# Second-part DMA semaphores, Pool start-up zero fills, and the PSUM home and schedule of the one-hot value transposes

A Trainium2 kernel in raw Bass, reviewed for correctness before it was run.

## The reference

~~~python
import numpy as np
import jax
import jax.numpy as jnp
def _softmax(x, axis=-1):
    return jax.nn.softmax(x, axis=axis)
def _gelu(x):
    return jax.nn.gelu(x, approximate=True)
def _silu(x):
    return jax.nn.silu(x)
def _sigmoid(x):
    return jax.nn.sigmoid(x)
def _layernorm(x, axis=-1, eps=1e-05):
    m = jnp.mean(x, axis=axis, keepdims=True)
    v = jnp.var(x, axis=axis, keepdims=True)
    return (x - m) / jnp.sqrt(v + eps)
def _scatter_add(tgt, idx, src, axis=0):
    return tgt.at[idx].add(src)
def _segment_sum(src, seg, n):
    return jax.ops.segment_sum(src, seg, n)
kernel_name = 'mk_seq_postln_d2_jaxref_r8_0f54eb'
def setup_inputs(seed: int=0):
    np.random.seed(seed)
    _w = jnp.asarray
    def _L0_attn_setup():
        import jax, jax.numpy as jnp
        import numpy as np
        B, L = (2, 128)
        D_MODEL, D_CKV, D_CQ = (128, 32, 64)
        N_HEAD, D_HEAD, D_ROPE = (8, 64, 32)
        N_IDX_HEAD = 4
        K_TS, LW = (96, 64)
        ROPE_BASE = 10000.0
        def _pope(x, angles):
            cos, sin = (jnp.cos(angles), jnp.sin(angles))
            mu1, mu2 = jnp.split(jax.nn.softplus(x), 2, axis=-1)
            return jnp.concatenate([mu1 * cos - mu2 * sin, mu1 * sin + mu2 * cos], axis=-1)
        def _forward(x, W_dkv, W_uk, W_uv, W_dq, W_uq, W_qr, W_kr, W_out, idx_wq, idx_wk, idx_w, raw_delta):
            B_, L_, _ = x.shape
            c_kv = x @ W_dkv
            q_i = (x @ idx_wq).reshape(B_, L_, N_IDX_HEAD, D_HEAD)
            k_i = x @ idx_wk
            s_i = jax.nn.relu(jnp.einsum('bthd,bsd->bths', q_i, k_i))
            I = jnp.einsum('bths,h->bts', s_i, idx_w)
            qpos = jnp.arange(L_)[:, None]
            kpos = jnp.arange(L_)[None, :]
            local = (kpos >= qpos - LW + 1) & (kpos <= qpos)
            causal = kpos > qpos
            I = jnp.where(local[None], jnp.inf, I)
            I = jnp.where(causal[None], -jnp.inf, I)
            kk = min(K_TS, L_)
            _, idx = jax.lax.top_k(I, kk)
            bi = jnp.arange(B_)[:, None, None]
            key_c = (c_kv @ W_uk)[bi, idx].reshape(B_, L_, kk, N_HEAD, D_HEAD)
            value = (c_kv @ W_uv)[bi, idx].reshape(B_, L_, kk, N_HEAD, D_HEAD)
            c_q = x @ W_dq
            query_c = (c_q @ W_uq).reshape(B_, L_, N_HEAD, D_HEAD)
            half = D_ROPE // 2
            theta = 1.0 / ROPE_BASE ** (2.0 * jnp.arange(half, dtype=jnp.float32) / D_ROPE)
            delta = -2.0 * jnp.pi * jax.nn.sigmoid(raw_delta)
            angles_q = jnp.arange(L_, dtype=jnp.float32)[:, None] * theta[None, :] + delta
            query_r = _pope((c_q @ W_qr).reshape(B_, L_, N_HEAD, D_ROPE), angles_q[None, :, None, :])
            kr_sel = (x @ W_kr)[bi, idx]
            angles_k = jnp.arange(kk, dtype=jnp.float32)[:, None] * theta[None, :] + delta
            key_r = _pope(kr_sel, angles_k[None, None, :, :])
            scale = (D_HEAD + D_ROPE) ** (-0.5)
            q_c = query_c.transpose(0, 2, 1, 3)
            q_r = query_r.transpose(0, 2, 1, 3)
            k_c = key_c.transpose(0, 3, 1, 2, 4)
            v = value.transpose(0, 3, 1, 2, 4)
            scores = (jnp.einsum('bhld,bhlkd->bhlk', q_c, k_c) + jnp.einsum('bhld,blkd->bhlk', q_r, key_r)) * scale
            attn = jax.nn.softmax(scores.astype(jnp.float32), axis=-1).astype(v.dtype)
            out = jnp.einsum('bhlk,bhlkd->bhld', attn, v)
            out = out.transpose(0, 2, 1, 3).reshape(B_, L_, N_HEAD * D_HEAD)
            return out @ W_out
        key = jax.random.key(seed)
        ks = jax.random.split(key, 14)
        def w(k, shape, fan_in):
            return jax.random.normal(k, shape, dtype=jnp.float32) * fan_in ** (-0.5)
        return {'x': jax.random.normal(ks[0], (B, L, D_MODEL), dtype=jnp.float32), 'W_dkv': w(ks[1], (D_MODEL, D_CKV), D_MODEL), 'W_uk': w(ks[2], (D_CKV, N_HEAD * D_HEAD), D_CKV), 'W_uv': w(ks[3], (D_CKV, N_HEAD * D_HEAD), D_CKV), 'W_dq': w(ks[4], (D_MODEL, D_CQ), D_MODEL), 'W_uq': w(ks[5], (D_CQ, N_HEAD * D_HEAD), D_CQ), 'W_qr': w(ks[6], (D_CQ, N_HEAD * D_ROPE), D_CQ), 'W_kr': w(ks[7], (D_MODEL, D_ROPE), D_MODEL), 'W_out': w(ks[8], (N_HEAD * D_HEAD, D_MODEL), N_HEAD * D_HEAD), 'idx_wq': w(ks[9], (D_MODEL, N_IDX_HEAD * D_HEAD), D_MODEL), 'idx_wk': w(ks[10], (D_MODEL, D_HEAD), D_MODEL), 'idx_w': jnp.ones((N_IDX_HEAD,), dtype=jnp.float32), 'raw_delta': jax.random.normal(ks[11], (D_ROPE // 2,), dtype=jnp.float32) * 0.1}
    _L0_attn_in = _L0_attn_setup()
    def _L0_ffn_setup():
        import math
        import jax, jax.numpy as jnp
        import numpy as np
        CAPACITY_FACTOR = 1.25
        key = jax.random.key(seed)
        ks = jax.random.split(key, 5)
        B, S, H, F, E = (4, 512, 128, 128, 32)
        scale_in = 1.0 / math.sqrt(H)
        scale_mid = 1.0 / math.sqrt(F)
        return {'x': jax.random.normal(ks[0], (B, S, H), dtype=jnp.float32), 'w_router': jax.random.normal(ks[1], (H, E), dtype=jnp.float32) * scale_in, 'w_gate': jax.random.normal(ks[2], (E, H, F), dtype=jnp.float32) * scale_in, 'w_up': jax.random.normal(ks[3], (E, H, F), dtype=jnp.float32) * scale_in, 'w_down': jax.random.normal(ks[4], (E, F, H), dtype=jnp.float32) * scale_mid}
    _L0_ffn_in = _L0_ffn_setup()
    def _L1_attn_setup():
        import jax, jax.numpy as jnp
        import numpy as np
        SHIFTS = (-32, -16, -4, -1, 1, 4, 16, 32)
        LN_EPS = 1e-05
        key = jax.random.key(seed)
        k_x, k_g, k_v, k_gm, k_bt = jax.random.split(key, 5)
        B, L, D = (4, 512, 128)
        n = len(SHIFTS) + 1
        scale = 1.0 / np.sqrt(D)
        x = jax.random.normal(k_x, (B, L, D), dtype=jnp.float32)
        gate_W = jax.random.normal(k_g, (n * D, D), dtype=jnp.float32) * scale
        value_W = jax.random.normal(k_v, (D, D), dtype=jnp.float32) * scale
        gamma = jnp.ones((D,), dtype=jnp.float32)
        beta = jnp.zeros((D,), dtype=jnp.float32)
        return {'x': x, 'gate_W': gate_W, 'value_W': value_W, 'gamma': gamma, 'beta': beta}
    _L1_attn_in = _L1_attn_setup()
    def _L1_ffn_setup():
        import jax, jax.numpy as jnp
        import numpy as np
        B, T, D = (2, 256, 128)
        E, K, H = (8, 2, 88)
        SH = 88 * 2
        EPS = 1e-20
        STD = 0.02
        key = jax.random.key(seed)
        ks = jax.random.split(key, 8)
        return {'x': jax.random.normal(ks[0], (B, T, D), jnp.float32), 'Wg': jax.random.normal(ks[1], (E, D), jnp.float32) * STD, 'W1': jax.random.normal(ks[2], (E, D, H), jnp.float32) * STD, 'W3': jax.random.normal(ks[3], (E, D, H), jnp.float32) * STD, 'W2': jax.random.normal(ks[4], (E, H, D), jnp.float32) * STD, 'Ws1': jax.random.normal(ks[5], (D, SH), jnp.float32) * STD, 'Ws3': jax.random.normal(ks[6], (D, SH), jnp.float32) * STD, 'Ws2': jax.random.normal(ks[7], (SH, D), jnp.float32) * STD}
    _L1_ffn_in = _L1_ffn_setup()
    _d = {'L0_attn_x': _L0_attn_in['x'], 'L0_attn_W_dkv': _L0_attn_in['W_dkv'], 'L0_attn_W_uk': _L0_attn_in['W_uk'], 'L0_attn_W_uv': _L0_attn_in['W_uv'], 'L0_attn_W_dq': _L0_attn_in['W_dq'], 'L0_attn_W_uq': _L0_attn_in['W_uq'], 'L0_attn_W_qr': _L0_attn_in['W_qr'], 'L0_attn_W_kr': _L0_attn_in['W_kr'], 'L0_attn_W_out': _L0_attn_in['W_out'], 'L0_attn_idx_wq': _L0_attn_in['idx_wq'], 'L0_attn_idx_wk': _L0_attn_in['idx_wk'], 'L0_attn_idx_w': _L0_attn_in['idx_w'], 'L0_attn_raw_delta': _L0_attn_in['raw_delta'], 'L0_ffn_w_router': _L0_ffn_in['w_router'], 'L0_ffn_w_gate': _L0_ffn_in['w_gate'], 'L0_ffn_w_up': _L0_ffn_in['w_up'], 'L0_ffn_w_down': _L0_ffn_in['w_down'], 'L1_attn_gate_W': _L1_attn_in['gate_W'], 'L1_attn_value_W': _L1_attn_in['value_W'], 'L1_attn_gamma': _L1_attn_in['gamma'], 'L1_attn_beta': _L1_attn_in['beta'], 'L1_ffn_Wg': _L1_ffn_in['Wg'], 'L1_ffn_W1': _L1_ffn_in['W1'], 'L1_ffn_W3': _L1_ffn_in['W3'], 'L1_ffn_W2': _L1_ffn_in['W2'], 'L1_ffn_Ws1': _L1_ffn_in['Ws1'], 'L1_ffn_Ws3': _L1_ffn_in['Ws3'], 'L1_ffn_Ws2': _L1_ffn_in['Ws2']}
    _x0 = _d['L0_attn_x']
    _d['L0_attn_x'] = jax.random.normal(jax.random.fold_in(jax.random.key(seed), 1), (1, 2048, 128), dtype=_x0.dtype)
    del _x0
    return _d
def reference(L0_attn_x, L0_attn_W_dkv, L0_attn_W_uk, L0_attn_W_uv, L0_attn_W_dq, L0_attn_W_uq, L0_attn_W_qr, L0_attn_W_kr, L0_attn_W_out, L0_attn_idx_wq, L0_attn_idx_wk, L0_attn_idx_w, L0_attn_raw_delta, L0_ffn_w_router, L0_ffn_w_gate, L0_ffn_w_up, L0_ffn_w_down, L1_attn_gate_W, L1_attn_value_W, L1_attn_gamma, L1_attn_beta, L1_ffn_Wg, L1_ffn_W1, L1_ffn_W3, L1_ffn_W2, L1_ffn_Ws1, L1_ffn_Ws3, L1_ffn_Ws2):
    def _L0_attn_ref(x, W_dkv, W_uk, W_uv, W_dq, W_uq, W_qr, W_kr, W_out, idx_wq, idx_wk, idx_w, raw_delta):
        import jax, jax.numpy as jnp
        import numpy as np
        B, L = (2, 128)
        D_MODEL, D_CKV, D_CQ = (128, 32, 64)
        N_HEAD, D_HEAD, D_ROPE = (8, 64, 32)
        N_IDX_HEAD = 4
        K_TS, LW = (96, 64)
        ROPE_BASE = 10000.0
        def _pope(x, angles):
            cos, sin = (jnp.cos(angles), jnp.sin(angles))
            mu1, mu2 = jnp.split(jax.nn.softplus(x), 2, axis=-1)
            return jnp.concatenate([mu1 * cos - mu2 * sin, mu1 * sin + mu2 * cos], axis=-1)
        def _forward(x, W_dkv, W_uk, W_uv, W_dq, W_uq, W_qr, W_kr, W_out, idx_wq, idx_wk, idx_w, raw_delta):
            B_, L_, _ = x.shape
            c_kv = x @ W_dkv
            q_i = (x @ idx_wq).reshape(B_, L_, N_IDX_HEAD, D_HEAD)
            k_i = x @ idx_wk
            s_i = jax.nn.relu(jnp.einsum('bthd,bsd->bths', q_i, k_i))
            I = jnp.einsum('bths,h->bts', s_i, idx_w)
            qpos = jnp.arange(L_)[:, None]
            kpos = jnp.arange(L_)[None, :]
            local = (kpos >= qpos - LW + 1) & (kpos <= qpos)
            causal = kpos > qpos
            I = jnp.where(local[None], jnp.inf, I)
            I = jnp.where(causal[None], -jnp.inf, I)
            kk = min(K_TS, L_)
            _, idx = jax.lax.top_k(I, kk)
            bi = jnp.arange(B_)[:, None, None]
            key_c = (c_kv @ W_uk)[bi, idx].reshape(B_, L_, kk, N_HEAD, D_HEAD)
            value = (c_kv @ W_uv)[bi, idx].reshape(B_, L_, kk, N_HEAD, D_HEAD)
            c_q = x @ W_dq
            query_c = (c_q @ W_uq).reshape(B_, L_, N_HEAD, D_HEAD)
            half = D_ROPE // 2
            theta = 1.0 / ROPE_BASE ** (2.0 * jnp.arange(half, dtype=jnp.float32) / D_ROPE)
            delta = -2.0 * jnp.pi * jax.nn.sigmoid(raw_delta)
            angles_q = jnp.arange(L_, dtype=jnp.float32)[:, None] * theta[None, :] + delta
            query_r = _pope((c_q @ W_qr).reshape(B_, L_, N_HEAD, D_ROPE), angles_q[None, :, None, :])
            kr_sel = (x @ W_kr)[bi, idx]
            angles_k = jnp.arange(kk, dtype=jnp.float32)[:, None] * theta[None, :] + delta
            key_r = _pope(kr_sel, angles_k[None, None, :, :])
            scale = (D_HEAD + D_ROPE) ** (-0.5)
            q_c = query_c.transpose(0, 2, 1, 3)
            q_r = query_r.transpose(0, 2, 1, 3)
            k_c = key_c.transpose(0, 3, 1, 2, 4)
            v = value.transpose(0, 3, 1, 2, 4)
            scores = (jnp.einsum('bhld,bhlkd->bhlk', q_c, k_c) + jnp.einsum('bhld,blkd->bhlk', q_r, key_r)) * scale
            attn = jax.nn.softmax(scores.astype(jnp.float32), axis=-1).astype(v.dtype)
            out = jnp.einsum('bhlk,bhlkd->bhld', attn, v)
            out = out.transpose(0, 2, 1, 3).reshape(B_, L_, N_HEAD * D_HEAD)
            return out @ W_out
        return _forward(x, W_dkv, W_uk, W_uv, W_dq, W_uq, W_qr, W_kr, W_out, idx_wq, idx_wk, idx_w, raw_delta)
    def _L0_ffn_ref(x, w_router, w_gate, w_up, w_down):
        import math
        import jax, jax.numpy as jnp
        import numpy as np
        CAPACITY_FACTOR = 1.25
        B, S, H = x.shape
        E = w_gate.shape[0]
        T = B * S
        C = int(math.ceil(CAPACITY_FACTOR * T / E))
        xt = x.reshape(T, H)
        logits = xt @ w_router
        probs = jax.nn.softmax(logits, axis=-1)
        top1 = jnp.argmax(probs, axis=-1)
        gate = jnp.take_along_axis(probs, top1[:, None], axis=1)[:, 0]
        onehot = jax.nn.one_hot(top1, E, dtype=jnp.int32)
        pos = jnp.cumsum(onehot, axis=0)[jnp.arange(T), top1] - 1
        accepted = pos < C
        slot = jnp.where(accepted, top1 * C + pos, E * C)
        buf = jnp.zeros((E * C + 1, H), dtype=x.dtype).at[slot].set(xt)
        buf = buf[:E * C].reshape(E, C, H)
        g = jnp.einsum('ech,ehf->ecf', buf, w_gate)
        u = jnp.einsum('ech,ehf->ecf', buf, w_up)
        y = jnp.einsum('ecf,efh->ech', jax.nn.silu(g) * u, w_down)
        out_tok = y.reshape(E * C, H)[jnp.clip(slot, 0, E * C - 1)]
        out_tok = jnp.where(accepted[:, None], out_tok * gate[:, None], 0.0)
        return (xt + out_tok).reshape(B, S, H)
    def _L1_attn_ref(x, gate_W, value_W, gamma, beta):
        import jax, jax.numpy as jnp
        import numpy as np
        SHIFTS = (-32, -16, -4, -1, 1, 4, 16, 32)
        LN_EPS = 1e-05
        B, L, D = x.shape
        n = len(SHIFTS) + 1
        v = jnp.einsum('bld,ed->ble', x, value_W)
        stacked = jnp.stack([v] + [jnp.roll(v, -s, axis=1) for s in SHIFTS], axis=2)
        gates = jax.nn.sigmoid(jnp.einsum('bld,ed->ble', x, gate_W))
        gates = gates.reshape(B, L, n, D)
        out = jnp.sum(stacked * gates, axis=2)
        mu = jnp.mean(out, axis=-1, keepdims=True)
        var = jnp.mean(jnp.square(out - mu), axis=-1, keepdims=True)
        return (out - mu) * jax.lax.rsqrt(var + LN_EPS) * gamma + beta
    def _L1_ffn_ref(x, Wg, W1, W3, W2, Ws1, Ws3, Ws2):
        import jax, jax.numpy as jnp
        import numpy as np
        B, T, D = (2, 256, 128)
        E, K, H = (8, 2, 88)
        SH = 88 * 2
        EPS = 1e-20
        STD = 0.02
        b, t, d = x.shape
        n = b * t
        xf = x.reshape(n, d)
        gates = jax.nn.softmax(xf @ Wg.T, axis=-1)
        top_v, top_i = jax.lax.top_k(gates, K)
        masked = jnp.zeros_like(gates).at[jnp.arange(n)[:, None], top_i].set(top_v)
        masked = masked / (masked.sum(-1, keepdims=True) + EPS)
        h = jnp.einsum('nd,edh->enh', xf, W1)
        g = jnp.einsum('nd,edh->enh', xf, W3)
        y = jnp.einsum('enh,ehd->end', jax.nn.silu(h) * g, W2)
        routed = jnp.einsum('ne,end->nd', masked, y)
        shared = jax.nn.silu(xf @ Ws1) * (xf @ Ws3) @ Ws2
        return (routed + shared).reshape(b, t, d)
    x = L0_attn_x
    x = _layernorm(x + _L0_attn_ref(x, L0_attn_W_dkv, L0_attn_W_uk, L0_attn_W_uv, L0_attn_W_dq, L0_attn_W_uq, L0_attn_W_qr, L0_attn_W_kr, L0_attn_W_out, L0_attn_idx_wq, L0_attn_idx_wk, L0_attn_idx_w, L0_attn_raw_delta), axis=-1)
    x = _layernorm(x + _L0_ffn_ref(x, L0_ffn_w_router, L0_ffn_w_gate, L0_ffn_w_up, L0_ffn_w_down), axis=-1)
    x = _layernorm(x + _L1_attn_ref(x, L1_attn_gate_W, L1_attn_value_W, L1_attn_gamma, L1_attn_beta), axis=-1)
    x = _layernorm(x + _L1_ffn_ref(x, L1_ffn_Wg, L1_ffn_W1, L1_ffn_W3, L1_ffn_W2, L1_ffn_Ws1, L1_ffn_Ws3, L1_ffn_Ws2), axis=-1)
    return x
_drawn_inputs = setup_inputs
def setup_inputs(seed=0):
    import zlib
    import numpy as np
    out = dict(_drawn_inputs(seed))
    spreads = {'L0_attn_idx_w': (1.0, 0.2), 'L1_attn_gamma': (1.0, 0.2), 'L1_attn_beta': (0.0, 0.1)}
    factors = {'L0_attn_raw_delta': 8.0,
     'L1_ffn_Wg': 8.0,
     'L1_ffn_W1': 8.0,
     'L1_ffn_W3': 8.0,
     'L1_ffn_W2': 8.0,
     'L1_ffn_Ws1': 8.0,
     'L1_ffn_Ws3': 8.0,
     'L1_ffn_Ws2': 8.0}
    for name, (base, spread) in spreads.items():
        noise = np.random.default_rng([zlib.crc32(name.encode()), seed]).standard_normal(out[name].shape)
        drawn = base * np.exp(spread * noise) if base else spread * noise
        out[name] = jnp.asarray(drawn.astype(out[name].dtype))
    for name, factor in factors.items():
        out[name] = (out[name] * factor).astype(out[name].dtype)
    return out
~~~

## The kernel before

This version failed with a data race:

~~~text
RaceCondition: Serialization hazard (Pool instruction with Q7 core 4 writing SBUF partitions 64-79 then Pool instruction with Q7 core 0 writing SBUF partitions 64-79): the earlier instruction is Pool instruction #6 and engine Pool is only synchronized with Pool instructions through #4 when the current instruction issues; two Q7 cores both reading, or both writing, the same 16 SBUF partitions at the same time can corrupt data and hang the Pool engine (seen on trn2 hardware). Make the Pool engine wait for the earlier instruction's completion before it issues the current one.
Earlier instruction:
I-293 :  PL Memset out=[dt.float32@ohsum_set:[[32, 128], [1, 32]]] mode=Const constant=0  update:S[s_zeroed]++1
Current instruction:
I-294 :  PL Memset out=[dt.float32@klocT_set+135168:[[2112, 64], [1, 64]]] mode=Const constant=0  update:S[s_zeroed]++1
~~~

Parts that the change does not touch are left out, as marked.

~~~python
from contextlib import ExitStack
import numpy as np
import concourse.bass as bass
from concourse import mybir
F32 = mybir.dt.float32
BF16 = mybir.dt.bfloat16
F16 = mybir.dt.float16
U32 = mybir.dt.uint32
ALU = mybir.AluOpType
ACT = mybir.ActivationFunctionType
P = 128
L = 2048
D = 128
NT = L // P
CKV, CQ = 32, 64
NH, DH, DR = 8, 64, 32
HALF = DR // 2
NIH = 4
KTS, LW = 96, 64
NSEL = KTS - LW
SCALE = (DH + DR) ** -0.5
ROPE_BASE = 10000.0
QB = 16
NB = P // QB
GPB = 4
NG = NB * GPB
WIN = QB + LW
NS = P + WIN
PAD = LW
BIG = 1.0e30
LOW = -3.0e38
E0, C0 = 32, 80
NSLOT = E0 * C0
EG = 4
NEG = E0 // EG
NXB = 4
NEW = 5
ONE_HOT = (1, 2, 4)
KTM = max(ONE_HOT, default=0) + 1
KW = 3 * DR
GW = GPB * KW
RING_G, RING_X = 21, 3
RING = RING_G + RING_X
NVS, NOH = 7, 6
LAG_S, LAG_M, LAG_E, LAG_R, LAG_N, LAG_T, LAG_W = 1, 2, 3, 4, 5, 6, 7
SHIFTS = (0, -32, -16, -4, -1, 1, 4, 16, 32)
NGATE = len(SHIFTS)
ROLL = 32
E1, H1 = 8, 88
HID = (E1 + 2) * H1
NHB = -(-HID // P)
HLAST = HID - P * (NHB - 1)
BLOCKS = (NHB - 1,) + tuple(range(NHB - 1))
WR = 32
CH = 512
NCH = L // CH
TPC = CH // P
LN_EPS = 1e-5
SUM_EPS = 1e-20
# ... lines 60 to 72 left out
INDEX_END = NB * (NT - 2) - -1
START_ROOM = 0.25
TOP_STEPS = 12
# ... lines 76 to 129 left out
C_ID = 0
C_MASK = C_ID + P
C_MASK0 = C_MASK + NS
C_IM = C_MASK0 + NS
C_IM0 = C_IM + P
C_TRI = C_IM0 + P
C_IOTA = C_TRI + P
C_RC = C_IOTA + E0
C_RS = C_RC + HALF
C_ONES = C_RS + HALF
C_EPS = C_ONES + P
C_KEY = C_EPS + 1
C_N = C_KEY + KTM
# ... lines 143 to 176 left out
def program(nc, dram, out):
    with ExitStack() as ctx:
        def sb(name, shape, dt=F32):
            return ctx.enter_context(nc.sbuf_tensor(name, shape, dt))
        def sem(name):
            return ctx.enter_context(nc.semaphore(name))
        key_rows = nc.dram_tensor("key_rows", (L, DR + CKV), F32, kind="Internal").ap()
        val_rows_h = nc.dram_tensor("val_rows", (PAD + L, CKV), F32, kind="Internal")
        val_rows = val_rows_h.ap()
        idx_rows = nc.dram_tensor("idx_rows", (max(len(ONE_HOT), 1), P, NSEL), F16, kind="Internal").ap()
        xslots = nc.dram_tensor("xslots", (NSLOT, D), F32, kind="Internal").ap()
        yslots = nc.dram_tensor("yslots", (NSLOT, D), F32, kind="Internal").ap()
# ... lines 189 to 217 left out
        G = sb("G", [P, 2 * NG * P])
# ... lines 219 to 228 left out
        R = sb("R", [P, 2, NIH, CH])
        SC = sb("SC", [P, 2, L])
        top = sb("top", [P, 4, 8])
        QF = sb("QF", [P, NH, P])
# ... lines 233 to 235 left out
        Q = sb("Q", [P, 2, P, NH])
        KT = sb("KT", [P, 2, GPB, P])
        S = sb("S", [P, 2, NS])
        PR = sb("PR", [P, 4, 2 * P])
        PT = sb("PT", [P, 2, 2 * P])
        V = sb("V", [WIN, 2, NB, CKV])
        ot_region = sb("ot_region", [P, 2 * NB * QB * NH])
        OT = ot_region[0:CKV, :].rearrange("p (a b q h) -> p a b q h", a=2, b=NB, q=QB)
# ... lines 244 to 277 left out
        EW = 3 * EG * D
# ... lines 279 to 292 left out
        psK = ctx.enter_context(nc.psum_tensor("psK", [P, CH], F32))
        psX = ctx.enter_context(nc.psum_tensor("psX", [P, CH], F32))
        psS = [ctx.enter_context(nc.psum_tensor(f"psS{i}", [P, CH], F32)) for i in range(2)]
        psP = ctx.enter_context(nc.psum_tensor("psP", [P, CH], F32))
        psI = [ctx.enter_context(nc.psum_tensor(f"psI{i}", [P, CH], F32)) for i in range(2)]
        psM = ctx.enter_context(nc.psum_tensor("psM", [P, CH], F32))
        PX = psX[:, 0:P]
# ... lines 300 to 319 left out
                c, sn = tab[:, 2 * k, :, :], tab[:, 2 * k + 1, :, :]
                for dst, a, b, op in ((2 * k, c, sn, ALU.subtract), (2 * k + 1, sn, c, ALU.add)):
                    link(eng.tensor_tensor(tmp[:, 0, :, :], a, cd, ALU.mult))
                    link(eng.tensor_tensor(tmp[:, 1, :, :], b, sd, ALU.mult))
                    link(eng.tensor_tensor(rot[:, dst, :, :], tmp[:, 0, :, :], tmp[:, 1, :, :], op))
        def proj_banks(c):
            return [psI[0], psI[1], psK, psX] if c == 0 else [psS[1], psP, psK, psX]
        def scatter(pool, t):
            pool.wait_ge(s["slots_ready"], t + 1)
            pool.indirect_dma_start(
                xslots, bass.IndirectOffsetOnAxis(ap=slot_in[:, t:t + 1], axis=0), x1[:, t % 4, :], None,
                bounds_check=NSLOT - 1, oob_is_err=False).then_inc(s_sct[t % 4], 16)
        CHUNKS = L // CH
        ring_block = [n for n in range(NT * NB) if n // NB not in ONE_HOT]
        hot_block = [n for n in range(NT * NB) if n // NB in ONE_HOT]
        flat = G[:, :]
        strips = {}
        for region, view, parts in (
                ("G", flat, (("x2", NT * D), ("x2T", L), ("vT", L + 2 * ROLL), ("acc", CH), ("tmp", CH), ("mvs", 64))),
                ("R", R[:, :, :, :].rearrange("p a h n -> p (a h n)"), (("yg", NT * D), ("sig", 4 * CH))),
                ("SC", SC[:, :, :].rearrange("p a n -> p (a n)"),
                 (("xb", NXB * EG * D), ("xbT", 2 * EG * C0), ("yb", 2 * EG * D))),
                ("Q", Q[:, :, :, :].rearrange("p a q h -> p (a q h)"), (("x3", 2 * CH), ("x3T", 2 * CH))),
                ("OT", ot_region[:, :], (("sl", 2 * CH), ("hd", 2 * CH))),
                ("OT, before", ot_region[:, :], (("hid", 2 * EG * C0), ("sil", 2 * EG * C0))),
                ("KT", KT[:, :, :, :].rearrange("p a g n -> p (a g n)"), (("n1", CH), ("s2", CH))),
                ("QF", QF[:, :, :].rearrange("p h n -> p (h n)"), (("accf", CH), ("res", CH))),
                ("PT", PT[:, :, :].rearrange("p a n -> p (a n)"), (("tmp2", CH),)),
                ("PR", PR[:, :, :].rearrange("p a n -> p (a n)"), (("hd2", CH),)),
                ("V", V[:, :, :, :].rearrange("p a b n -> p (a b n)"), (("wT", CH // 2),))):
            at = 0
            for name, size in parts:
                strips[name] = view[:, at:at + size]
                at += size
            assert at <= view.shape[1], (region, at)
        second_sync, second_gpsimd, second_tensor, second_scalar, second_vector = second_part(nc, dram, out, ctx, sem, strips, dict(
            cst=cst, ident=ident, xr=xr, gm=gm, slot_out=slot_out, w_ex=w_ex, s_we=s_we, load_experts=load_experts,
            w_value=w_value, w_gates=w_gates, w_up=w_up, w_down=w_down, gamma=gamma, beta=beta, w_g8=w_g8,
            spread=spread_f.bitcast(BF16), ident16=ident_f.bitcast(BF16),
            xslots=xslots, yslots=yslots, first=s, s_sct=s_sct,
            spare=[(s_g[i], 64 * len(range(i, len(ring_block), RING))) for i in range(10)], banks=[psK, psX, psI[0], psI[1], psS[0], psP, psS[1], psM]))
        with nc.Block() as block:
            @block.sync
            def _(sp):
                sp.dma_start(w_idxk[:, 0:DH], dram["idx_wk"]).then_inc(s["ld_w"], 16)
                sp.dma_start(w_idxk[:, DH:P], dram["idx_wk"]).then_inc(s["ld_w"], 16)
                sp.dma_start(xT[:, 0:CH], dram["xT"][:, 0:CH]).then_inc(s["ld_x"], 16)
                sp.dma_start(w_idxq[:, :], dram["idx_wq"]).then_inc(s["ld_w"], 16)
                sp.dma_start(w_dq[:, :], dram["W_dq"]).then_inc(s["ld_w"], 16)
                sp.dma_start(w_kv[:, 0:DR], dram["W_kr"]).then_inc(s["ld_w"], 16)
                sp.dma_start(w_kv[:, DR:DR + CKV], dram["W_dkv"]).then_inc(s["ld_w"], 16)
                sp.dma_start(w_i[:, :], dram["idx_w"]).then_inc(s["ld_w"], 16)
                sp.dma_start(raw[:, :], dram["raw"]).then_inc(s["ld_raw"], 16)
                sp.dma_start(xT[:, CH:], dram["xT"][:, CH:]).then_inc(s["ld_x2"], 16)
                sp.dma_start(cst[:, :], dram["cst"]).then_inc(s["ld_cst"], 16)
                sp.dma_start(tab[:, :, :, :], dram["tab"]).then_inc(s["ld_tab"], 16)
# ... lines 376 to 381 left out
                sp.dma_start(xr[:, :, :], dram["x"]).then_inc(s["ld_late"], 16)
                sp.wait_ge(s["zeroed"], 1)
                sp.dma_start(val_rows[0:PAD, :], zrow[0:PAD, 0:CKV]).then_inc(s["val_out"], 16)
                for i in range(4):
                    n = NSLOT // 4
                    sp.dma_start(xslots[n * i:n * (i + 1), :].rearrange("(p r) d -> p (r d)", p=P),
                                 zrow[:, :]).then_inc(s["zslots"], 16)
                sp.wait_ge(s["mu"], 5)
                sp.wait_ge(s["zeroed"], 5)
                sp.wait_ge(s["lat_row"], 4)
                sp.dma_start(key_rows.rearrange("(t p) d -> p t d", p=P), grow).then_inc(s["kr_out"], 16)
# ... lines 393 to 395 left out
                def load_indices(t, b):
                    n = NB * t + b
                    m = hot_order(n)
                    if m >= 2:
                        sp.wait_ge(s["oh"], hot_tiles(n - 1 if b >= 1 else NB * ONE_HOT[m // NB - 1] + NB - 1))
                    else:
                        sp.wait_ge(s["lrot"], 2)
                    sp.wait_ge(s["ix_w"], 64 * (m // NB + 1))
                    row = idx_rows[m // NB, QB * b:QB * (b + 1), :].rearrange("q r -> (q r)")
                    sp.dma_start(idx_all[m % 2], row.partition_broadcast(P)).then_inc(s_ib[m % 2], 16)
                for t in range(NT):
                    if t in ONE_HOT:
# ... lines 408 to 411 left out
                    if t == 0:
                        for b in range(4):
                            sp.dma_start(V[:, 0, b, :], val_rows[PAD:PAD + WIN, :]).then_inc(s["v_ld"], 16)
                        src = bass.AP(val_rows_h, 4 * QB * CKV, [[CKV, WIN], [QB * CKV, NB - 4], [1, CKV]])
                        sp.dma_start(V[:, 0, 4:, :], src).then_inc(s["v_ld"], 16)
                    else:
                        src = bass.AP(val_rows_h, P * t * CKV, [[CKV, WIN], [QB * CKV, NB], [1, CKV]])
                        sp.wait_ge(s["v_ld"], 16 * (4 + t))
                        sp.dma_start(V[:, t % 2, :, :], src).then_inc(s["v_ld"], 16)
                    if t in ONE_HOT:
                        for b in range(2, NB):
                            load_indices(t, b)
                    if t + 1 in ONE_HOT:
# ... lines 425 to 427 left out
                        for a in range(GPB):
                            sp.dma_start(to[a], idx_half[o][32 * a:32 * a + 32, :]).then_inc(s["ix_w"], 16)
                sp.wait_ge(s["oh_mm"], hot_tiles(NT * NB))
                sp.wait_ge(s["i_relu"], 4 * chunk_base(NT))
# ... lines 432 to 436 left out
                sp.wait_ge(s["q_mm"], NT)
                sp.dma_start(w_down, dram["W_hid2"]).then_inc(s["ld_l1"], 16)
                sp.dma_start(gamma, dram["gamma"]).then_inc(s["ld_l1"], 16)
                sp.dma_start(beta, dram["beta"]).then_inc(s["ld_l1"], 16)
                sp.dma_start(w_g8, dram["Wg"]).then_inc(s["ld_l1"], 16)
                sp.dma_start(spread_f, dram["spread"]).then_inc(s["ld_l1"], 16)
                sp.dma_start(ident_f, dram["ident16"]).then_inc(s["ld_l1"], 16)
                sp.wait_ge(s["pv"], NB * NT)
                sp.dma_start(w_up[:, 0, :], dram["W_hid1"]).then_inc(s["ld_l1"], 16)
                sp.dma_start(w_up[:, 1, :], dram["W_hid3"]).then_inc(s["ld_l1"], 16)
                second_sync(sp)
            @block.gpsimd
            def _(pool):
                pool.memset(zrow[:, :], 0.0).then_inc(s["zeroed"], 1)
                pool.memset(ohsum[:, :], 0.0).then_inc(s["zeroed"], 1)
                pool.memset(klocT[2 * DR:, 0:PAD], 0.0).then_inc(s["zeroed"], 1)
                pool.memset(PR[:, :, NS:], 0.0).then_inc(s["zeroed"], 1)
                pool.memset(lrow[:, :, 0:2 * DR], 0.0).then_inc(s["zeroed"], 1)
                done = [0]
                def link(ins):
                    done[0] += 1
                    ins.then_inc(s["rope_p"], 1)
                    pool.wait_ge(s["rope_p"], done[0])
                pool.wait_ge(s["rope"], 6)
                pool.wait_ge(s["ld_tab"], 16)
                rotary_angles(pool, link, QF[:, 0:4, :].rearrange("p a (b f) -> p (a b) f", f=HALF).rearrange(
                    "p (a t) f -> p a t f", a=2), (2, 0))
                pool.wait_ge(s["kr_out"], 16)
                for t in range(NT):
                    if t not in ONE_HOT:
                        pool.wait_ge(s["idx_ready"], t + 1)
                        for g in range(NG):
# ... lines 469 to 476 left out
                            if g % GPB == 0 and o >= RING:
                                pool.wait_ge(s["pv"], ring_block[o - RING] + 1)
                            pool.indirect_dma_start(
                                ring[o % RING][:, g % GPB, DR:], None, key_rows,
                                bass.IndirectOffsetOnAxis(ap=idx[:, t, g:g + 1], axis=0),
                            ).then_inc(s_g[o % RING], 16)
                    if t == 4:
                        pool.wait_ge(s["zslots"], 64)
# ... lines 485 to 490 left out
            def _(pe):
                def index_pair(t, u):
# ... lines 493 to 499 left out
                    for i in range(2):
                        lhs = qiT[64 * i:64 * i + 64, pair, P * t:P * (t + 1)]
                        pe.matmul(psI[i][:, 0:w], lhs, kiT[64 * i:64 * i + 64, CH * c:CH * c + w],
                                  start=True, stop=True).then_inc(s["i_mm"], 1)
                pe.wait_ge(s["ld_w"], 16 * 7)
                pe.wait_ge(s["ld_x"], 16)
                def project(c):
# ... lines 507 to 513 left out
                project(0)
                pe.wait_ge(s["ld_x2"], 16)
                for h in range(2):
                    for i in range(8):
# ... lines 518 to 556 left out
                def front(n):
# ... lines 558 to 562 left out
                    if n >= 1:
                        pe.wait_ge(s["k_ev"], n)
                    else:
                        pe.wait_ge(s["lT_cp"], NT // 4)
                    for j in range(GPB):
                        mm = pe.transpose(psK[0:KW, P * j:P * (j + 1)], ring[ring_order(n) % RING][:, j, :], ident)
                    mm.then_inc(s["k_t"], 1)
                def front_one_hot(n):
                    t = n // NB
                    pe.wait_ge(s["k_ev"], n)
                    pe.wait_ge(s["kb"], 7)
                    for kt in range(t + 1):
                        o = hot_tiles(n) + kt
                        pe.wait_ge(s["oh"], o + 1)
                        for part in range(3):
                            mm = pe.matmul(psK[0:KW, :], key_part[part][:, kt, :], one_hot[o % NOH],
                                           start=(kt == 0 and part == 0), stop=(kt == t and part == 2),
                                           skip_group_check=True)
                        mm.then_inc(s["oh_mm"], 1)
                def values_transpose(n):
                    m = hot_order(n)
                    pe.wait_ge(s["k_ev"], n + 1)
                    if m >= 1:
                        pe.wait_ge(s["vs_cp"], m)
                    for j in range(GPB):
                        mm = pe.transpose(psP[:, 3 * P + CKV * j:3 * P + CKV * (j + 1)], KT[2 * DR:3 * DR, n % 2, j, :],
                                          ident[2 * DR:3 * DR, 2 * DR:3 * DR])
                    mm.then_inc(s["vs_t"], 1)
                def rank_transpose():
                    pe.wait_ge(s["rope"], 12)
                    pe.transpose(PX[0:2 * DR, 0:NSEL], rank_tab[0:NSEL, :, :, :].rearrange("p a k f -> p (a k f)"),
                                 ident[0:NSEL, 0:NSEL]).then_inc(s["w_mm"], 1)
                def scores(n):
                    t, b = divmod(n, NB)
                    if t in ONE_HOT:
                        values_transpose(n)
                    pe.wait_ge(s["k_ev"], n + 1)
                    pe.wait_ge(s["q_cp"], 2 * t + 2)
                    if n >= 2:
                        pe.wait_ge(s["s_min"], n - 1)
                    ps = psS[n % 2]
                    qb = Q[:, t % 2, QB * b:QB * (b + 1), :].rearrange("p q h -> p (q h)")
                    for j in range(GPB):
                        pe.matmul(ps[32 * j:32 * j + 32, 0:P], qb[0:KW, 32 * j:32 * j + 32], KT[0:KW, n % 2, j, :],
                                  start=True, stop=True, skip_group_check=True)
                    w0 = PAD if t == 0 and b < 4 else P * t + QB * b
                    pe.matmul(ps[:, P:NS], qb[2 * DR:, :], klocT[2 * DR:, w0:w0 + WIN],
                              start=True, stop=True, skip_group_check=True).then_inc(s["s_mm"], 1)
                def p_transpose(n):
                    pe.wait_ge(s["p_nrm"], n + 1)
                    if n >= 1:
                        pe.wait_ge(s["p_cp"], n)
                    if n >= 2:
                        pe.wait_ge(s["o_cp"], n - 1)
                    for i in range(2):
                        mm = pe.transpose(psP[:, P * i:P * (i + 1)], PR[:, n % 4, P * i:P * (i + 1)], ident)
                    mm.then_inc(s["p_t"], 1)
                def weighted(n):
                    t, b = divmod(n, NB)
                    pe.wait_ge(s["p_cp"], n + 1)
                    pe.wait_ge(s["v_ld"], 16 * (5 + t))
                    if n >= 1:
                        pe.wait_ge(s["o_cp"], n)
# ... lines 626 to 628 left out
                    if t in ONE_HOT:
                        pe.wait_ge(s["vs_cp"], hot_order(n) + 1)
                    for j in range(GPB):
                        rows = vs[hot_order(n) % NVS][:, j, :] if t in ONE_HOT \
# ... lines 633 to 658 left out
                for n in range(N0, N1):
# ... lines 660 to 670 left out
                    if n == -NB:
                        for i in range(NT // 4):
                            if i == 0:
                                pe.wait_ge(s["lrot"], 2)
                                pe.wait_ge(s["lat_row"], 4)
                                pe.wait_ge(s["zeroed"], 5)
                            if i >= 2:
                                pe.wait_ge(s["lT_cp"], i - 1)
# ... lines 679 to 701 left out
            def _(act):
# ... lines 703 to 724 left out
                def projected(c):
                    for i, (dst, rows) in enumerate(((kiT[:, :], P), (qiT[:, 0, :], P), (qiT[:, 1, :], P),
# ... lines 727 to 729 left out
                        if i in (1, 2):
                            to = to.rearrange("p (t a g) -> p t a g", t=TPC, a=GPB)
                            src = src.rearrange("p (t g a) -> p t a g", t=TPC, a=GPB)
                        act.activation(to, src, ACT.Copy).then_inc(s["kproj_cp"], 1)
                projected(0)
                for h in range(2):
# ... lines 736 to 741 left out
                for dst, lat in ((grow, DR), (lrow, 2 * DR)):
                    for h in range(2):
                        src = [psS[0], psM][h][:, :].rearrange("p (t d) -> p t d", d=64)[:, :, DR:]
                        act.activation(dst[:, 8 * h:8 * h + 8, lat:lat + CKV], src, ACT.Copy).then_inc(s["lat_row"], 1)
                    if dst is grow:
                        for u in range(2):
# ... lines 748 to 750 left out
                act.wait_ge(s["w_mm"], 1)
                act.activation(w_q[:, 0:NH * CKV], psP[0:CQ, 0:NH * CKV], ACT.Copy).then_inc(s["w_cp"], 1)
                for j in range(2):
                    act.wait_ge(s["w_mm"], 2 + j)
                    act.activation(w_vo[:, 4 * j:4 * j + 4, :].rearrange("p h d -> p (h d)"), psP[0:CKV, :],
                                   ACT.Copy).then_inc(s["w_cp"], 1)
                def q_softplus(t):
                    act.wait_ge(s["q_chain"], 10 * t + 1)
# ... lines 759 to 762 left out
                    act.activation(QF[:, :, 2 * DR:3 * DR], psM[:, 0:NH * CKV].rearrange("p (h d) -> p h d", h=NH),
                                   ACT.Copy, scale=-SCALE).then_inc(s["qf_a"], 1)
                    act.activation(qe[:, :, :, :], qe[:, :, :, :], ACT.Exp).then_inc(s["q_e"], 1)
                    act.wait_ge(s["q_e"], 2 * t + 1)
                    act.activation(qe[:, :, :, :], qe[:, :, :, :], ACT.Ln, bias=1.0).then_inc(s["q_e"], 1)
                def q_copies(t):
                    act.wait_ge(s["q_chain"], 10 * t + 6)
                    act.activation(QF[:, :, DR:DR + HALF], QF[:, :, HALF:DR], ACT.Copy).then_inc(s["qf_a"], 1)
                    act.activation(QF[:, :, DR + HALF:2 * DR], QF[:, :, 0:HALF], ACT.Copy,
                                   scale=-1.0).then_inc(s["qf_a"], 1)
                def q_evac(t, j):
# ... lines 774 to 776 left out
                    act.activation(Q[:, t % 2, :, 4 * j:4 * j + 4].rearrange("p q h -> p h q"),
                                   psM[:, :].rearrange("p (h q) -> p h q", h=4), ACT.Copy).then_inc(s["q_cp"], 1)
                def exps(n):
                    act.wait_ge(s["s_min"], n + 1)
                    if n == 0:
                        act.wait_ge(s["zeroed"], 5)
                    if n >= 4:
                        act.wait_ge(s["p_t"], n - 3)
                    act.activation(PR[:, n % 4, 0:NS], S[:, n % 2, :], ACT.Exp, bias=nmin[:, n % 2:n % 2 + 1],
                                   scale=-1.0, accum_out=psumr[:, n % 4:n % 4 + 1]).then_inc(s["p_exp"], 1)
                def p_norm(n):
                    act.wait_ge(s["orec"], n + 1)
                    pr = PR[:, n % 4, 0:NS]
                    act.activation(pr, pr, ACT.Copy, scale=rinv[:, n % 2:n % 2 + 1]).then_inc(s["p_nrm"], 1)
                def k_copy(n):
                    if n // NB in ONE_HOT:
                        return
                    act.wait_ge(s["k_t"], ring_order(n) + 1)
                    if n >= 2:
                        act.wait_ge(s["s_mm"], n - 1)
                    act.activation(KT[0:KW, n % 2, :, :].rearrange("p g i -> p (g i)"), psK[0:KW, :],
                                   ACT.Copy).then_inc(s["k_ev"], 1)
                def values_copy(n):
                    m = hot_order(n)
                    act.wait_ge(s["vs_t"], m + 1)
                    if m >= NVS:
                        act.wait_ge(s["pv"], hot_block[m - NVS] + 1)
                    else:
                        act.wait_ge(s["kproj"], 4 * CHUNKS)
                    act.activation(vs[m % NVS].rearrange("p j n -> p (j n)"), psP[:, 3 * P:], ACT.Copy
                                   ).then_inc(s["vs_cp"], 1)
                def rank_copy():
                    act.wait_ge(s["w_mm"], 4)
                    act.wait_ge(s["zslots"], 64)
                    act.wait_ge(s["val_out"], 32)
                    act.activation(rank_t[0:2 * DR, :], PX[0:2 * DR, 0:NSEL], ACT.Copy).then_inc(s["w_cp"], 1)
                def p_copy(n):
                    act.wait_ge(s["p_t"], n + 1)
                    if n >= 1:
                        act.wait_ge(s["pv"], n)
                    act.activation(PT[:, n % 2, :], psP[:, 0:2 * P], ACT.Copy).then_inc(s["p_cp"], 1)
                def o_copy(n):
                    t, b = divmod(n, NB)
                    act.wait_ge(s["pv"], n + 1)
                    if b == 0 and t >= 2:
                        act.wait_ge(s["y_mm"], t - 1)
                    act.activation(OT[:, t % 2, b, :, :].rearrange("p q h -> p (q h)"), psP[0:CKV, 2 * P:3 * P],
                                   ACT.Copy).then_inc(s["o_cp"], 1)
                def norm_scale(t):
                    act.wait_ge(s["bn"], 3 * t + 3)
# ... lines 827 to 830 left out
                def x1_copy(t):
                    act.wait_ge(s["x1_n"], t + 1)
                    act.activation(xr[:, t, :], x1[:, t % 4, :], ACT.Copy, scale=2.0).then_inc(s["x1d"], 1)
                    act.wait_ge(s["x1_t"], t + 1)
                    act.activation(x1T[:, :], PX, ACT.Copy).then_inc(s["x1_cp"], 1)
                def gate_exp(t):
                    act.wait_ge(s["rt"], 5 * t + 1)
                    act.activation(rex[:, :], rlog[:, :], ACT.Exp, bias=rsm[:, 0:1],
                                   accum_out=rsm[:, 1:2]).then_inc(s["lg_e"], 1)
                for n in range(N0, N1):
                    st, b = divmod(n, NB)
                    if 0 <= n - LAG_N < NT * NB:
                        p_norm(n - LAG_N)
                    if 0 <= n - LAG_E < NT * NB:
                        exps(n - LAG_E)
                    if 0 <= n - LAG_T < NT * NB:
                        p_copy(n - LAG_T)
                    if 0 <= n - LAG_W < NT * NB:
                        o_copy(n - LAG_W)
                    if 0 <= n - LAG_S - 1 < NT * NB and (n - LAG_S - 1) // NB in ONE_HOT:
                        values_copy(n - LAG_S - 1)
                    if n == 2:
                        rank_copy()
                    for t, u in index_pairs.get(n - 1, ()):
                        relu_pair(t, u)
                    if 0 <= n < NT * NB:
                        k_copy(n)
                    if n == -NB:
                        for i in range(NT // 4):
                            act.wait_ge(s["lT"], 4 * i + 4)
                            act.activation(klocT[2 * DR:, PAD + CH * i:PAD + CH * (i + 1)], [psK, psP][i % 2][2 * DR:, :],
                                           ACT.Copy).then_inc(s["lT_cp"], 1)
                    if 0 <= st + 1 < NT:
                        if b == 1:
                            q_softplus(st + 1)
                        if b == 3:
# ... lines 867 to 880 left out
            def _(dve):
# ... lines 882 to 898 left out
                def topk_step(t, k):
# ... lines 900 to 905 left out
                    if k == 11:
                        if t in ONE_HOT:
                            dve.wait_ge(s["zslots"], 64)
                            dve.wait_ge(s["val_out"], 32)
                            dve.tensor_copy(idx_half[ONE_HOT.index(t)], idxf[:, :]).then_inc(s["topk"], 1)
                        else:
                            dve.transpose(idx[:, t, :], idxf[:, :]).then_inc(s["topk"], 1)
# ... lines 913 to 1004 left out
                def g_rotate(n):
# ... lines 1006 to 1008 left out
                    o = ring_order(n)
                    dve.wait_ge(s_g[o % RING], 64 * (o // RING + 1))
                    slot = ring[o % RING]
                    mu = slot[:, :, None, DR:2 * DR].to_broadcast([P, GPB, 2, DR])
# ... lines 1013 to 1015 left out
                def key_match(n):
                    m = hot_order(n)
                    dve.wait_ge(s_ib[m % 2], 16 * (m // 2 + 1))
                    for kt in range(n // NB + 1):
                        o = hot_tiles(n) + kt
# ... lines 1021 to 1024 left out
                def key_rank(n):
# ... lines 1026 to 1031 left out
                    dve.tensor_tensor(to, src, rank_t[0:KW, None, :].to_broadcast([KW, QB, NSEL]),
                                      ALU.mult).then_inc(s["k_ev"], 1)
                def split_keys():
                    dve.wait_ge(s["zslots"], 64)
# ... lines 1036 to 1052 left out
                def s_minimum(n):
# ... lines 1054 to 1058 left out
                    dve.tensor_tensor_reduce(out=S[:, n % 2, :], in0=psS[n % 2][:, 0:NS], in1=cst[:, m:m + NS],
                                             scale=1.0, scalar=3.0e38, op0=ALU.add, op1=ALU.min,
                                             accum_out=nmin[:, n % 2:n % 2 + 1]).then_inc(s["s_min"], 1)
                def row_inverse(n):
                    dve.wait_ge(s["p_exp"], n + 1)
# ... lines 1064 to 1153 left out
def second_part(nc, dram, out, ctx, sem, m, k):
# ... lines 1155 to 1159 left out
    GC = EG * C0
# ... lines 1161 to 1179 left out
    def sb(name, shape, dt=F32):
        return ctx.enter_context(nc.sbuf_tensor(name, shape, dt))
# ... lines 1182 to 1185 left out
    lg = sb("lg", [P, TPC, E1])
    lmax = sb("lmax", [P, TPC])
    lsum = sb("lsum", [P, TPC])
    t8 = sb("t8", [P, TPC, 8])
    t8i = sb("t8i", [P, TPC, 8], U32)
    t8f = sb("t8f", [P, TPC, 8])
    oh = sb("oh", [P, 2, TPC, E1])
    wt = sb("wt", [P, 2, TPC, E1])
    den = sb("den", [P, 2, TPC])
    wsplit = sb("wsplit", [P, TPC, WR], BF16)
    out_rows = out.rearrange("(c t p) d -> c p t d", t=TPC, p=P)
    names = """xbt xbt_cp gate up silu hid y_mm y_cp z ln pool_r x2_n x2_t x2_cp v_mm v_cp wrap
        x2b gt_mm sig prod acc_done o_t lnc lnp x3_t x3_cp lg_mm rt lexp wts h_mm g_mm sl hd root d_mm dacc fin
        halfset wt_mm wt_cp rep hw""".split()
    s = {n: sem("t_" + n) for n in names}
    s_xb, at_xb = zip(*k["spare"][0:NXB])
    s_yst, at_yst = zip(*k["spare"][NXB:NXB + 2])
    s_yg, at_yg = zip(*k["spare"][NXB + 2:NXB + 2 + NCH])
    s_out = [sem(f"t_out{i}") for i in range(2)]
    def block_rows(i):
        return HLAST if BLOCKS[i] == NHB - 1 else P
    def block_cols(i):
        return slice(P * BLOCKS[i], P * BLOCKS[i] + block_rows(i))
    def gate_bank(n):
        return bank[n % 2 + (2 if n // NGATE == 1 else 0)]
    def second_sync(sp):
        def load_slots(g):
            if g == 0:
                sp.wait_ge(k["first"]["idx_ready"], NT)
                for i in range(4):
                    sp.wait_ge(k["s_sct"][i], 16 * NT // 4)
            if g >= NXB:
                sp.wait_ge(s["xbt"], g - NXB + 1)
            sp.dma_start(xb[0:C0, g % NXB, :, :],
                         k["xslots"][GC * g:GC * (g + 1), :].rearrange("(e c) d -> c e d", c=C0)
                         ).then_inc(s_xb[g % NXB], 16)
        for g in range(NXB):
            load_slots(g)
        for g in range(NXB, NEG):
            load_slots(g)
            if g < NEG - 1:
                sp.wait_ge(s["y_mm"], g - NXB + 1)
                k["load_experts"](sp, g + 1)
        for c in range(NCH):
# ... lines 1230 to 1232 left out
    def second_gpsimd(pool):
# ... lines 1234 to 1237 left out
        for i in range(2):
            pool.wait_ge(s_yst[i], at_yst[i] + 16 * NEG // 2)
        for t in range(NT):
            pool.indirect_dma_start(yg[:, t, :], None, k["yslots"],
                                    bass.IndirectOffsetOnAxis(ap=k["slot_out"][:, t:t + 1], axis=0)
                                    ).then_inc(s_yg[t // TPC], 16)
        done = [0]
        def root(n_stats):
# ... lines 1246 to 1250 left out
            done[0] += 1
        pool.wait_ge(s["x2_t"], NCH)
        pool.wait_ge(k["first"]["ld_l1"], 16 * 10)
        for c in range(NCH):
# ... lines 1255 to 1273 left out
    def second_tensor(pe):
        expert_gate, expert_linear = (bank[2], bank[6]), (bank[3], bank[7])
        def expert_transpose(g):
            pe.wait_ge(s_xb[g % NXB], at_xb[g % NXB] + 16 * (g // NXB + 1))
            if g >= 2:
                pe.wait_ge(s["xbt_cp"], g - 1)
# ... lines 1280 to 1326 left out
        def gates(c):
            for g in range(NGATE):
                n = NGATE * c + g
                if n == 0:
                    pe.wait_ge(s["x2_cp"], NCH)
                if n >= 2:
                    pe.wait_ge(s["sig"], n - 1)
                if g == 0 and c == 1:
                    pe.wait_ge(s["v_cp"], NCH)
                if g == 0 and c >= 2:
                    pe.wait_ge(s["x3_cp"], c)
# ... lines 1338 to 1422 left out
    def second_scalar(act):
# ... lines 1424 to 1428 left out
        def expert_store(g):
            act.wait_ge(s["y_mm"], g + 1)
            if g >= 2:
                act.wait_ge(s_yst[g % 2], at_yst[g % 2] + 16 * (g // 2))
            act.activation(yb[0:C0, g % 2, :, :].rearrange("p e n -> p (e n)"), bank[4 + g % 2][0:C0, :],
                           ACT.Copy).then_inc(s["y_cp"], 1)
            act.wait_ge(s["y_cp"], g + 1)
            act.dma_start(k["yslots"][GC * g:GC * (g + 1), :].rearrange("(e c) d -> c e d", c=C0),
                          yb[0:C0, g % 2, :, :]).then_inc(s_yst[g % 2], 16)
        for g in range(NEG):
            expert_silu(g)
# ... lines 1440 to 1443 left out
        for c in range(NCH):
# ... lines 1445 to 1450 left out
            act.wait_ge(s["x2_t"], c + 1)
            act.activation(x2T[:, CH * c:CH * (c + 1)], bank[c % 2][:, :], ACT.Copy).then_inc(s["x2_cp"], 1)
        act.preload_act_table_set("sigmoid_and_others")
        for c in range(NCH):
            act.wait_ge(s["v_mm"], c + 1)
            act.activation(vT[:, ROLL + CH * c:ROLL + CH * (c + 1)], bank[2 + c][:, :],
                           ACT.Copy).then_inc(s["v_cp"], 1)
        act.wait_ge(s["v_cp"], NCH)
        act.activation(vT[:, 0:ROLL], vT[:, L:L + ROLL], ACT.Copy).then_inc(s["wrap"], 1)
# ... lines 1460 to 1711 left out
def kernel(**inputs):
# ... lines 1713 to 1736 left out
    arrays = {
        "cst": consts,
        "tab": tables,
        "raw": np.concatenate([np.tile(raw, (P, 1)), np.tile(raw, P // HALF)[:, None]], 1),
# ... lines 1741 to 1744 left out
        "idx_w": np.tile(a("L0_attn_idx_w"), (P, 1)),
# ... lines 1746 to 1759 left out
        "gamma": np.tile(a("L1_attn_gamma"), (P, 1)),
        "beta": np.tile(a("L1_attn_beta"), (P, 1)),
# ... lines 1762 to 1770 left out
    dram = {n: nc.dram_tensor(f"in_{n}", v.shape, F32, kind="ExternalInput").ap() for n, v in arrays.items()}
    out = nc.dram_tensor("out_0", (L, D), F32, kind="ExternalOutput").ap()
# ... lines 1773 to 1776 left out
~~~

## The change

The change makes every Pool zero fill at start-up cover all 128 partitions, so that each Q7 core writes only its own 16. It moves the transposed values of the one-hot tiles out of the busy `psP` bank into unused columns of the `psS` bank that the same block's scores use, and copies them out right after that block's exponentials. It also rebuilds the list of finished DMA semaphores that the second part counts on from. Loads and stores from the sync and scalar queues now reuse semaphores that sync DMAs drove, and the Pool gathers keep Pool ones.

~~~diff
--- before.py
+++ after.py
@@ -331,8 +331,11 @@
                 bounds_check=NSLOT - 1, oob_is_err=False).then_inc(s_sct[t % 4], 16)
         CHUNKS = L // CH
         ring_block = [n for n in range(NT * NB) if n // NB not in ONE_HOT]
         hot_block = [n for n in range(NT * NB) if n // NB in ONE_HOT]
+        again = [(s_ib[i], 16 * len(range(i, len(hot_block), 2))) for i in range(2)]
+        again += [(s["v_ld"], 16 * (NT + 4)), (s["ix_w"], 64 * len(ONE_HOT)), (s["ld_w"], 16 * 7), (s["ld_x2"], 16)]
+        again += [(s_g[i], 64 * len(range(i, len(ring_block), RING))) for i in range(NCH)]
         flat = G[:, :]
         strips = {}
         for region, view, parts in (
                 ("G", flat, (("x2", NT * D), ("x2T", L), ("vT", L + 2 * ROLL), ("acc", CH), ("tmp", CH), ("mvs", 64))),
@@ -356,9 +359,9 @@
             cst=cst, ident=ident, xr=xr, gm=gm, slot_out=slot_out, w_ex=w_ex, s_we=s_we, load_experts=load_experts,
             w_value=w_value, w_gates=w_gates, w_up=w_up, w_down=w_down, gamma=gamma, beta=beta, w_g8=w_g8,
             spread=spread_f.bitcast(BF16), ident16=ident_f.bitcast(BF16),
             xslots=xslots, yslots=yslots, first=s, s_sct=s_sct,
-            spare=[(s_g[i], 64 * len(range(i, len(ring_block), RING))) for i in range(10)], banks=[psK, psX, psI[0], psI[1], psS[0], psP, psS[1], psM]))
+            again=again, banks=[psK, psX, psI[0], psI[1], psS[0], psP, psS[1], psM]))
         with nc.Block() as block:
             @block.sync
             def _(sp):
                 sp.dma_start(w_idxk[:, 0:DH], dram["idx_wk"]).then_inc(s["ld_w"], 16)
@@ -448,9 +451,9 @@
             @block.gpsimd
             def _(pool):
                 pool.memset(zrow[:, :], 0.0).then_inc(s["zeroed"], 1)
                 pool.memset(ohsum[:, :], 0.0).then_inc(s["zeroed"], 1)
-                pool.memset(klocT[2 * DR:, 0:PAD], 0.0).then_inc(s["zeroed"], 1)
+                pool.memset(klocT[:, 0:PAD], 0.0).then_inc(s["zeroed"], 1)
                 pool.memset(PR[:, :, NS:], 0.0).then_inc(s["zeroed"], 1)
                 pool.memset(lrow[:, :, 0:2 * DR], 0.0).then_inc(s["zeroed"], 1)
                 done = [0]
                 def link(ins):
@@ -579,28 +582,26 @@
                                            start=(kt == 0 and part == 0), stop=(kt == t and part == 2),
                                            skip_group_check=True)
                         mm.then_inc(s["oh_mm"], 1)
                 def values_transpose(n):
-                    m = hot_order(n)
-                    pe.wait_ge(s["k_ev"], n + 1)
-                    if m >= 1:
-                        pe.wait_ge(s["vs_cp"], m)
                     for j in range(GPB):
-                        mm = pe.transpose(psP[:, 3 * P + CKV * j:3 * P + CKV * (j + 1)], KT[2 * DR:3 * DR, n % 2, j, :],
+                        mm = pe.transpose(psS[n % 2][:, 2 * P + CKV * j:2 * P + CKV * (j + 1)], KT[2 * DR:3 * DR, n % 2, j, :],
                                           ident[2 * DR:3 * DR, 2 * DR:3 * DR])
                     mm.then_inc(s["vs_t"], 1)
                 def rank_transpose():
                     pe.wait_ge(s["rope"], 12)
                     pe.transpose(PX[0:2 * DR, 0:NSEL], rank_tab[0:NSEL, :, :, :].rearrange("p a k f -> p (a k f)"),
                                  ident[0:NSEL, 0:NSEL]).then_inc(s["w_mm"], 1)
                 def scores(n):
                     t, b = divmod(n, NB)
-                    if t in ONE_HOT:
-                        values_transpose(n)
                     pe.wait_ge(s["k_ev"], n + 1)
                     pe.wait_ge(s["q_cp"], 2 * t + 2)
                     if n >= 2:
                         pe.wait_ge(s["s_min"], n - 1)
+                    if n >= 2 and (n - 2) // NB in ONE_HOT:
+                        pe.wait_ge(s["vs_cp"], hot_order(n - 2) + 1)
+                    if t in ONE_HOT:
+                        values_transpose(n)
                     ps = psS[n % 2]
                     qb = Q[:, t % 2, QB * b:QB * (b + 1), :].rearrange("p q h -> p (q h)")
                     for j in range(GPB):
                         pe.matmul(ps[32 * j:32 * j + 32, 0:P], qb[0:KW, 32 * j:32 * j + 32], KT[0:KW, n % 2, j, :],
@@ -798,13 +799,14 @@
                                    ACT.Copy).then_inc(s["k_ev"], 1)
                 def values_copy(n):
                     m = hot_order(n)
                     act.wait_ge(s["vs_t"], m + 1)
+                    act.wait_ge(s["s_min"], n + 1)
                     if m >= NVS:
                         act.wait_ge(s["pv"], hot_block[m - NVS] + 1)
                     else:
                         act.wait_ge(s["kproj"], 4 * CHUNKS)
-                    act.activation(vs[m % NVS].rearrange("p j n -> p (j n)"), psP[:, 3 * P:], ACT.Copy
+                    act.activation(vs[m % NVS].rearrange("p j n -> p (j n)"), psS[n % 2][:, 2 * P:3 * P], ACT.Copy
                                    ).then_inc(s["vs_cp"], 1)
                 def rank_copy():
                     act.wait_ge(s["w_mm"], 4)
                     act.wait_ge(s["zslots"], 64)
@@ -842,14 +844,14 @@
                     if 0 <= n - LAG_N < NT * NB:
                         p_norm(n - LAG_N)
                     if 0 <= n - LAG_E < NT * NB:
                         exps(n - LAG_E)
+                        if (n - LAG_E) // NB in ONE_HOT:
+                            values_copy(n - LAG_E)
                     if 0 <= n - LAG_T < NT * NB:
                         p_copy(n - LAG_T)
                     if 0 <= n - LAG_W < NT * NB:
                         o_copy(n - LAG_W)
-                    if 0 <= n - LAG_S - 1 < NT * NB and (n - LAG_S - 1) // NB in ONE_HOT:
-                        values_copy(n - LAG_S - 1)
                     if n == 2:
                         rank_copy()
                     for t, u in index_pairs.get(n - 1, ()):
                         relu_pair(t, u)
@@ -1197,11 +1199,11 @@
     names = """xbt xbt_cp gate up silu hid y_mm y_cp z ln pool_r x2_n x2_t x2_cp v_mm v_cp wrap
         x2b gt_mm sig prod acc_done o_t lnc lnp x3_t x3_cp lg_mm rt lexp wts h_mm g_mm sl hd root d_mm dacc fin
         halfset wt_mm wt_cp rep hw""".split()
     s = {n: sem("t_" + n) for n in names}
-    s_xb, at_xb = zip(*k["spare"][0:NXB])
-    s_yst, at_yst = zip(*k["spare"][NXB:NXB + 2])
-    s_yg, at_yg = zip(*k["spare"][NXB + 2:NXB + 2 + NCH])
+    s_xb, at_xb = zip(*k["again"][0:NXB])
+    s_yst, at_yst = zip(*k["again"][NXB:NXB + 2])
+    s_yg, at_yg = zip(*k["again"][NXB + 2:NXB + 2 + NCH])
     s_out = [sem(f"t_out{i}") for i in range(2)]
     def block_rows(i):
         return HLAST if BLOCKS[i] == NHB - 1 else P
     def block_cols(i):
~~~

## The check

The check is the build for the chip, then a run in the instruction-level simulator with its race detector on. The run must end, and the outputs must be finite and agree with the reference within bounds. The ways it can end:

A. it passes
B. a data race: two accesses to the same memory (SBUF, PSUM or DRAM) that nothing orders, a PSUM bank conflict among them
C. a semaphore race: a wait that different increments can meet, or an increment or clear that is not ordered with a wait and can change what the wait sees
D. deadlock or hang: instructions wait on each other for ever, whether the build finds the cycle, the simulator stops, or the run times out
E. NaN or inf turns up in an output or on the way
F. wrong values: finite, but they differ from the reference by more than the check allows
G. a read of memory that was never written or still holds another tile's data, or an access out of bounds
H. the build refuses the kernel: no space, an operand or instruction that the hardware rules do not allow, or a check of the builder such as low-precision accumulation
I. the chip stops the program with an error

## The review, before the run

**Pool fills.** The reported hazard came from a 64-partition fill of `klocT` starting at partition 64, where Q7 core 0 served partitions 64-79 while core 4 still wrote them for `ohsum`. `pool.memset(klocT[:, 0:PAD], 0.0)` now spans 128 partitions. The reported offset 135168 = 64 * 2112 confirms that the tensor has the lower rows. `PR[:, :, NS:]` and the 128-row `ohsum` keep the same core mapping. The rotary ops that follow are each chained through `link`.

The new bytes are `klocT[0:64, 0:64]`. Every visible use of `klocT` starts at row `2 * DR`. If an omitted declaration aliases those rows, for instance a 64-row transposed latent, the fill would race with its writer. This place deserves the least trust.

**`psS` columns.** Scores fill columns 0 to NS = 208, and the values take 256 to 384 of a 512-column bank, so they are disjoint. Later `start=True` matmuls clear written-bits but not data, as the Trainium skill's PSUM page states, so the transposed values survive until they are copied.

**`psS` ordering between engines.**
- The PE writes bank n%2 only after `s_min` reaches n-1, so DVE has finished reading block n-2.
- If block n-2 was one-hot, the PE also waits for `hot_order(n - 2) + 1` on `vs_cp`, so ACT has finished too. This covers the non-hot successors 24, 25, 40 and 41.
- `values_copy(n)` waits for `vs_t` and for `s_min` at n+1. That follows `s_mm`, hence all PE writes of block n and DVE's read of the bank.
- The `k_ev` wait now stands before `values_transpose`, so `KT` is ready.

**`psP`.** Only `p_transpose` and `weighted` write it in the steady loop now. `p_copy(n)` waits for `pv` at n, and `p_transpose` waits for `p_cp` and `o_cp`. These close if the transpose comes before `weighted` in a PE slot. That order is omitted but unchanged.

**Deadlock.** `scores(n)` belongs to PE slot n+1 by `LAG_S`, and `values_copy(n-2)` runs in ACT slot n+1 after `p_norm(n-4)` and `exps(n-2)`. By the lags those need DVE slot n and PE slot n or earlier. The old copy sat after `o_copy` in the same ACT slot, so the new wait asks for less. The `vs` reuse wait names seven hot blocks back. Within a run of hot blocks that is `weighted(n-9)`, PE slot n-2.

**`vs`.** The copy is at lag 3 and its use at lag 7. The shape is 4 * 32 = 128 columns on both sides.

**Semaphore bases.**
- `s_ib`: 24 hot blocks, 12 each, 192.
- `v_ld`: 5 DMAs for tile 0 plus 15, 20 * 16 = 320 = `16 * (NT + 4)`.
- `ix_w`: 4 DMAs for 3 tiles, 192.
- `ld_w`: seven visible loads, 112, which is also the PE's wait. `ld_x2`: 16.
- `s_g[0..3]`: `range(i, 104, 24)` has 5 entries, 320.

`s_xb` takes the first four, `s_yst` takes `ld_w` and `ld_x2`, and `s_yg` takes `s_g[0..3]`. The later waits add 16 per load, 64 per store semaphore and 16 per gather to these bases.

**Order of old waits against new increments.** `load_slots(0)` waits for all 16 scatters, which depend on every tile's attention. The last `key_match`, `g_rotate` and `weighted` waits are therefore past. ACT's stores follow `y_mm`, long after the early waits on `ld_w` and `ld_x2`. Store g waits for store g-2 on its semaphore.

**Mixed issuers.** `ld_w` and `ld_x2` go from the sync queue to the scalar queue. Both are hardware-generated and separated in time.

**Numerics.** The values are the same fp32 transposes in another bank. Only the omitted parts could surprise.

The previous run stopped at start-up, so it says little about later races. Each visible suspicion closes; the residue is an alias, or an omitted bank or Pool hazard.

Chances: A 56%, B 20%, C 6%, D 5%, E 1%, F 5%, G 2%, H 4%, I 1%.

Forecast: A

## The result

The version passed the check. It also gave the right result on a Trainium2 chip.

## Why

The run decides the Pool question. In the earlier version "Pool instruction #6", the `ohsum` fill, was followed by the 64-partition `klocT` fill, and the run stopped at the latter. The tool named core 4 for partitions 64-79 in the first and core 0 for the same partitions in the second.

A fill that starts at partition 64 hands its first 16 partitions to core 0. `pool.memset(klocT[:, 0:PAD], 0.0)` starts at partition 0 and covers all 128, so each core meets only its own 16 again. The Trainium skill's GPSIMD page says that nothing holds one core back for another between consecutive Pool instructions, except what an instruction's own implementation does. Program order therefore could not have saved the old form. The extra bytes, rows 0-63 of the first 64 columns, raised no race in this run.

The `psS` move rests on three orderings.

- **PE after DVE and ACT.** `scores(n)` writes bank n%2 after `pe.wait_ge(s["s_min"], n - 1)` and, if block n-2 was one-hot, after `pe.wait_ge(s["vs_cp"], hot_order(n - 2) + 1)`. `values_transpose` is now called below both waits. Left at its old place at the top, it would write a bank that ACT might still read.
- **The condition names block n-2, not n.** The hot blocks are 8-23 and 32-39. Blocks 24, 25, 40 and 41 are not hot but reuse a bank from which values are copied. A test on t alone would have left those four unordered.
- **ACT after DVE.** `act.wait_ge(s["s_min"], n + 1)` keeps ACT's read of the values apart from DVE's read of the scores. The columns differ (0-208 and 256-384), but that does not help: the skill's PSUM page counts two engines reading one bank and quadrant as a collision. `exps(n)`, just ahead in the same queue, already waits for that count. As the code stands the line adds nothing; it would matter if the copy were moved to a slot before that of `exps(n)`, as in the old version.

Progress depends on where the copy stands in ACT's slot. By the printed lag constants, `scores(n)` falls in PE slot n+1 and waits for `values_copy(n-2)`, in ACT slot n+1.

Ahead of that copy in its slot are only `p_norm(n-4)` and `exps(n-2)`, which need PE and DVE work up to slot n. After `p_copy`, the copy would stand behind a wait for `p_transpose(n-5)`, which is PE slot n+1 itself. Progress would then depend on the order inside the PE slot, which is in lines left out. That arrangement was not run.

The semaphore bases must equal the finished counts exactly.

- `s_ib`: 12 DMAs on each, 192.
- `v_ld`: 5 + 15 DMAs, 320.
- `ix_w`: 12 DMAs, 192.
- `ld_w`: 7 DMAs, 112.
- `ld_x2`: one DMA, 16.
- `s_g[0..3]`: 5 ring blocks of 64, 320 each.

All match the list `again`. Had the four extra first-tile loads been forgotten, the base of `v_ld` would be 256. `expert_transpose(2)` would then wait for 272, which 320 already meets, and could read `xb` before its load.

`load_slots(0)` waits for `idx_ready` and all 16 scatters before it adds anything. By then the attention waits on these counters are past.

The evidence does not settle whether the old `psP` placement or the old `spare` list was faulty, because that run ended at start-up. In its printed lines, the first transpose of a hot run waited for `k_ev` and at most an old `vs_cp`. Neither is a wait on ACT's `o_copy` read of `psP`, and what stood ahead of the transpose in the PE slot is in lines left out. No run with one of the three changes removed is shown.

## On a chip

This version also gave the right result on a Trainium2 chip, so a pass in the simulator alone is not the last word here; how many chip runs there were is not shown. The skill's PSUM page says that a bank collision on a chip raises an error status and can give wrong data. The tool message likewise says that the Q7 overlap was seen on trn2 hardware.

## The review in hindsight

The forecast was right. The deciding steps were the `psS` ordering list, which found that the `vs_cp` wait "covers the non-hot successors 24, 25, 40 and 41", and the recount of every base against its DMAs.

Calling the new `klocT` rows 0-63 the least trusted place was fair, since the declaration is left out; the run raised no race there.

The deadlock paragraph's main argument, that the work ahead of the copy in its slot needs "DVE slot n and PE slot n or earlier", was right and carries the conclusion. Its comparison, "The old copy sat after `o_copy` in the same ACT slot, so the new wait asks for less", adds little: the old version stopped at start-up, and for blocks 24, 25, 40 and 41 it had no such wait. The new copy stands ahead of `p_copy` and `o_copy`, so nothing before it in its slot needs the PE's current slot, whatever the order inside that slot.

The Pool paragraph did not mention the last fill, `lrow`, which is also written from partition 0.

## What to carry to other kernels

Check the start partitions of consecutive Pool instructions that nothing waits between, because a fill that begins at partition 64 puts core 0 on partitions that another core may still be writing for a fill that began at partition 0. When a second use is added to a PSUM bank, order every engine pair by bank, disjoint columns included, and follow the bank to its next writer even where that writer belongs to the other branch. When a finished semaphore is counted on from, recount every DMA that raised it: a base that is too low lets the next wait pass before its load.
